# A change to a kernel

A Trainium2 kernel in raw Bass. Each change is traced through the code before it is run; then its result is given, and at the end why.

## The inputs

From the reference program:

~~~python
kernel_name = 'mk_decoder_preln_d1_seqx_r4_7ee32b'
~~~

The reference program's inputs, by name, type and shape:

~~~text
x: float32 [8, 512, 256]
ctx_1024: float32 [8, 512, 256]
L0_attn_Wq: float32 [16, 256, 16]
L0_attn_bq: float32 [16, 16]
L0_attn_Wk: float32 [16, 256, 16]
L0_attn_bk: float32 [16, 16]
L0_attn_Wv: float32 [16, 256, 16]
L0_attn_bv: float32 [16, 16]
L0_attn_Wo: float32 [256, 256]
L0_attn_bo: float32 [256]
L0_xattn_Wq: float32 [256, 256]
L0_xattn_bq: float32 [256]
L0_xattn_Wk: float32 [256, 256]
L0_xattn_bk: float32 [256]
L0_xattn_Wv: float32 [256, 256]
L0_xattn_bv: float32 [256]
L0_ffn_ln1_scale: float32 [256]
L0_ffn_ln1_shift: float32 [256]
L0_ffn_wq: float32 [256, 256]
L0_ffn_wk: float32 [256, 256]
L0_ffn_wv: float32 [256, 256]
L0_ffn_wo: float32 [256, 256]
L0_ffn_bo: float32 [256]
L0_ffn_ln2_scale: float32 [256]
L0_ffn_ln2_shift: float32 [256]
L0_ffn_gate_w: float32 [256, 8]
L0_ffn_w1: float32 [8, 256, 512]
L0_ffn_w2: float32 [8, 256, 512]
L0_ffn_w3: float32 [8, 512, 256]
~~~

## The kernel

This version passes the check below. Parts that the changes do not touch are left out, as marked.

~~~python
from contextlib import ExitStack
import concourse.bass as bass
from concourse import mybir
ALU = mybir.AluOpType
ACT = mybir.ActivationFunctionType
AX_X = mybir.AxisListType.X
F32 = mybir.dt.float32
F32R = mybir.dt.float32r
BF16 = mybir.dt.bfloat16
I32 = mybir.dt.int32
U32 = mybir.dt.uint32
P = 128
NSEQ = 8
SEQ = 512
D = 256
KC = D // P
TT = SEQ // P
NT = NSEQ * TT
H = 16
DK = D // H
HG = 4
NG = H // HG
EPS = 1e-5
MASKED = -1e30
E_N = 8
HID = 512
HC = HID // P
# ... lines 28 to 31 left out
ROW = D + 2
def wait(eng, sem, value):
    if not (isinstance(value, int) and value <= 0):
        eng.wait_ge(sem, value)
def wait_apart(eng, sem, value, passed):
    eng.wait_ge(sem, value)
    eng.sem_inc(passed, 1)
SPLIT = ((0, 0), (0, 1), (1, 0))
PRO, FIRST, MID, LAST, DRAIN = -1, 0, 1, NSEQ - 1, NSEQ
# ... lines 41 to 48 left out
def runs(kind, off):
    at = {PRO: -1, FIRST: 0, MID: 1, LAST: NSEQ - 1, DRAIN: NSEQ}[kind] + off
    return 0 <= at < NSEQ
class Turns:
    def __init__(self, hooks):
        self.jobs = [(name, off, bank) for at in sorted(hooks) for name, off, bank in hooks[at] if bank is not None]
    def count(self, kind, bank, upto=None):
# ... lines 56 to 61 left out
    def before(self, c, kind, name):
        bank = next(b for n, _, b in self.jobs if n == name)
        local = self.count(kind, bank, name)
        pro = self.count(PRO, bank)
        if kind == PRO:
            return local
        if kind == FIRST:
            return pro + local
        first = pro + self.count(FIRST, bank)
        mid = self.count(MID, bank)
        if kind == DRAIN:
            return first + mid * (NSEQ - 2) + self.count(LAST, bank) + local
        return (c - 1) * mid + (first + local)
# ... lines 75 to 81 stand in the diff
assert NU == len(KEY_UNITS)
KEY_DONE = [max(u for u, (kt, _) in enumerate(KEY_UNITS) if kt == t) + 1 for t in range(TT)]
ROW_BANKS = 3
PT_OFF = [HG * sum(SEQ - P * j for j in range(t)) for t in range(TT + 1)]
PV_AT = {1: 0, 4: 1, 7: 2, 9: 3}
VCOLS = 32
# ... lines 88 to 113 stand in the diff
    (3, 7): [("ct1", -1, 1)],
    (3, 9): [("wo0", -1, 0)],
    (3, 10): [("wo1", -1, 1), ("out", -1, None)],
# ... lines 117 to 158 stand in the diff
        sums = sb("sums", [P, TT, HG])
        ctx_tok = sb("ctx_tok", [P, TT, D])
        w_loaded = [probs[0][:, n * KC * D:(n + 1) * KC * D].rearrange("p (c n) -> p c n", c=KC) for n in range(3)]
        ctx_t = hn[:].rearrange("p t d -> p (t d)").rearrange("p (c n) -> p c n", c=KC)
        row_ps = [ctx.enter_context(nc.psum_tensor(f"{name}_row{i}", [P, SEQ], F32)) for i in range(ROW_BANKS)]
        key_ps = [ctx.enter_context(nc.psum_tensor(f"{name}_key{i}", [P, SEQ], F32)) for i in range(2)]
        ctx_ps = ctx.enter_context(nc.psum_tensor(f"{name}_ctx", [P, SEQ], F32))
        misc_ps = [ctx.enter_context(nc.psum_tensor(f"{name}_misc{i}", [P, SEQ], F32)) for i in range(2)]
# ... lines 167 to 174 stand in the diff
        max_steps, max_out = sem("max_steps"), [sem(f"max_out{i}") for i in range(2)]
# ... lines 176 to 186 stand in the diff
                row = (c, g) if runs(kind, 0) else None
                back2 = (c, g - 2) if g >= 2 else (c - 1, g + 2)
                key = back2 if runs(kind, 0 if g >= 2 else -1) else None
                back3 = (c, 0) if g == 3 else (c - 1, g + 1)
# ... lines 191 to 197 left out
        def late_hooks(c, kind, g, at, lag, flush=True):
            if lag <= at < NU:
                yield from hooks(c, kind, g, at - lag)
            if at == (NU - 1 if flush else NU):
                for step in range(NU - lag, NU):
                    yield from hooks(c, kind, g, step)
        def tiles(c):
            return bass.ds(c * TT, TT)
        with nc.Block() as block:
            @block.sync
            def _(sp):
# ... lines 209 to 213 left out
                    load_x(1, 1)
                sp.dma_start(wo[:], w["wo"].rearrange("(c p) n -> p c n", p=P)).then_inc(weights_in, 16)
                if first:
                    for src, dst in zip((w["wq"], w["wk"], w["wv"]), w_loaded):
# ... lines 218 to 227 stand in the diff
                    for src, dst in ((w["ln_scale"], ln_scale), (w["ln_shift"], ln_shift)):
                        sp.dma_start(dst[:], src.rearrange("(c p) -> p c", p=P),
                                     allow_slow_non_contiguous=True).then_inc(weights_in, 16)
                sp.dma_start(bo_row[:], w["bo"].rearrange("(o n) -> o n", o=1).to_broadcast([P, D])).then_inc(weights_in, 16)
# ... lines 232 to 234 left out
                def load_rows(c, g, parity):
                    wait_apart(sp, parts_out[parity][g // 2], (c - parity) * 16 + 32, passed["sp"])
                    wait(sp, key_scores, ((c - 1) * NG + (g + 1)) * NU)
                    for rows, order, j0 in ((q_rows, QROWS, 0), (k_rows, KROWS, 1)):
                        src = part_dram[parity, j0 + g // 2 * 2]
                        for r, part in enumerate(order):
                            sp.dma_start(rows[g][r * DK:(r + 1) * DK, :, :],
                                         src[part, (g % 2) * 64:(g % 2) * 64 + 64, :].rearrange("(h d) t -> d h t", h=HG)
                                         ).then_inc(rows_in[g], 16)
                def body(c, kind, parity):
# ... lines 245 to 248 left out
                    for g, row, key, pv in slots(c, kind):
                        for step in range(NU):
                            for job, b, bank, turn in hooks(c, kind, g, step):
                                if job[:2] == "mt":
# ... lines 253 to 256 left out
                                    sp.dma_start(q_rows[mg][SROWS:MROWS, :, :].rearrange("s h t -> s (h t)"),
                                                 max_dram[mg].rearrange("s r t -> s (r t)")).then_inc(max_in[mg], 16)
                            for job, b, bank, turn in late_hooks(c, kind, g, step, LAG_STORE, flush=False):
                                if job in PARTS:
# ... lines 261 to 273 stand in the diff
                                             x_sb[:, tiles(b), :]).then_inc(stream_out, 16)
                each_body(sp, body)
                if not first:
                    sp.wait_ge(stream_out, NSEQ * 16)
# ... lines 278 to 280 left out
            def _(pe):
# ... lines 282 to 326 left out
                def product(out, lhs, rhs, sem_=None):
                    for kc in range(KC):
                        mm = pe.matmul(out, lhs(kc), rhs(kc), start=(kc == 0), stop=(kc == KC - 1), skip_group_check=True)
                    if sem_ is not None:
                        mm.then_inc(sem_, 1)
                def body(c, kind, parity):
                    if kind == FIRST:
                        pe.wait_ge(ones_done, NG)
                    for g, row, key, pvg in slots(c, kind):
                        for step in range(NU):
# ... lines 337 to 342 left out
                            for job, b, bank, turn in hooks(c, kind, g, step):
                                if bank is None:
                                    continue
                                out, full = misc_ps[bank], misc_full[bank]
                                wait(pe, misc_free[bank], turn)
                                k = int(job[2]) if len(job) == 3 else int(job[1])
                                if job[:2] == "ut":
# ... lines 350 to 366 stand in the diff
                                    for t in range(2):
                                        split_product(out[:, t * D:(t + 1) * D], lambda kc, i: ht[i][:, kc, (2 * k + t) * P:(2 * k + t + 1) * P],
                                                      lambda kc, i: w_parts[2][i][:, kc, :], full if t == 1 else None)
                                elif job[:2] == "ct":
                                    transposes(out, [ctx_tok[:, t, k * P:(k + 1) * P] for t in range(TT)], full)
                                elif job[:2] == "wo":
                                    if k == 0:
                                        pe.wait_ge(misc_free[1], ATT_TURNS.before(c, kind, "ct1") + 1)
# ... lines 375 to 385 stand in the diff
                    n = SEQ - kt * P
                    if u == 0:
                        wait(act, pv_done, c * NG + (g - 1))
                    act.wait_ge(key_scores, (c * NG + g) * NU + (u + 1))
                    at = PT_OFF[kt] + heads[0] * n
                    act.activation(probs[g % 2][:, at:at + len(heads) * n], key_ps[(u + g) % 2][:, 0:len(heads) * n],
                                   ACT.Exp, scale=DK ** -0.5).then_inc(exp_done, 1)
                def body(c, kind, parity):
                    for g, row, key, pvg in slots(c, kind):
                        for step in range(NU):
# ... lines 396 to 433 stand in the diff
                            act.activation(ctx_raw[:], ctx_ps[:], ACT.Copy).then_inc(ctx_out, 1)
                each_body(act, body)
            @block.vector
            def _(dve):
                def ln_stats(b, n, src):
# ... lines 439 to 443 left out
                    for t in range(TT):
                        ins = dve.bn_aggr(mv[:, t, :], stats[:, t, :])
                    ins.then_inc(ln_steps, 1)
# ... lines 447 to 486 stand in the diff
                            for i in range(2):
                                dve.memset(values[i][:, :, :, DK:DK + 1], 1.0)
# ... lines 489 to 497 stand in the diff
                                n = (qt + 1) * P
# ... lines 499 to 515 stand in the diff
                                    max_to_parts(b, int(job[2]))
                                elif job == "stats1":
# ... lines 518 to 533 stand in the diff
                                    dve.wait_ge(misc_full[bank], turn + 1)
                                    src = misc_ps[bank][:].rearrange("p (t h n) -> p t h n", t=TT, h=HG)
                                    dve.reciprocal(sums[:], src[:, :, :, DK]).then_inc(sums_done, 1)
# ... lines 537 to 541 left out
                                elif job in ("wo0", "wo1"):
# ... lines 543 to 549 left out
                                    else:
                                        ys = y_sb[:, bass.ds(b * TT + 2 * k, 2), :]
                                        dve.tensor_tensor(ys, src, ys, ALU.add).then_inc(misc_free[bank], 1)
                                        dve.wait_ge(misc_free[bank], turn + 1)
                                        dve.tensor_tensor(xs, ys, xs, ALU.add).then_inc(stream_done, 1)
# ... lines 555 to 568 stand in the diff
                                for kt in range(TT):
                                    if step == KEY_DONE[kt] - 1:
                                        wait_apart(pool, exp_done, (kc_ * NG + kg) * NU + KEY_DONE[kt], passed["pool"])
                                        p = probs[kg % 2][:, PT_OFF[kt]:PT_OFF[kt + 1]].rearrange("p (h n) -> p h n", h=HG)[:, :, 0:P]
# ... lines 573 to 595 stand in the diff
    neg_mask = ctx.enter_context(nc.sbuf_tensor("neg_mask", [P, P], BF16))
    minus_half = ctx.enter_context(nc.sbuf_tensor("minus_half", [P, 1], F32))
    filled = ctx.enter_context(nc.semaphore("filled"))
    passed = {e: ctx.enter_context(nc.semaphore(f"passed_{e}")) for e in ("sp", "dve", "pool", "act")}
    with nc.Block() as block:
        @block.gpsimd
        def _(pool):
# ... lines 603 to 613 left out
    return dict(ident=ident, ident_bf=ident_bf, neg_mask=neg_mask, minus_half=minus_half, passed=passed)
CROSS_HOOKS = {
# ... lines 616 to 623 left out
    (3, 0): [("q0", 1, 0)],
    (3, 1): [("q1", 1, 1)],
    (3, 2): [("v1", 1, 1)],
}
CROSS_TURNS = Turns(CROSS_HOOKS)
CROSS_STEPS = 3
def cross_phase(nc, consts, x_sb, w, ctx_dram):
    ident, minus_half = consts["ident"], consts["minus_half"]
    with ExitStack() as ctx:
        def sb(n, shape, dt=F32):
            return ctx.enter_context(nc.sbuf_tensor(f"cross_{n}", shape, dt))
        def psum(n):
            return [ctx.enter_context(nc.psum_tensor(f"cross_{n}{i}", [P, SEQ], F32)) for i in range(2)]
        def sem(n):
            return ctx.enter_context(nc.semaphore(f"cross_{n}"))
        def pair(n, shape):
            return [sb(f"{n}_{part}", shape, F32R) for part in ("hi", "lo")]
        w_rows = [sb(f"{n}_rows", [P, KC, D]) for n in ("wq", "wk", "wv")]
        w_turned = [pair(f"{n}_turned", [P, KC, D]) for n in ("wq", "wk", "wv")]
        bq, bk, bv_row = sb("bq", [P, KC]), sb("bk", [P, KC]), sb("bv_row", [P, D])
        stats, mv = sb("stats", [P, TT, 6]), sb("mv", [P, TT, 2])
        var_eps, rstd = sb("var_eps", [P, TT]), sb("rstd", [P, TT])
        hn, ht = sb("hn", [P, TT, D]), pair("ht", [P, KC, SEQ])
# ... lines 647 to 650 left out
        values = [pair(f"values{i}", [P, TT, D]) for i in range(2)]
        row_max, minus_max = sb("row_max", [P, 2]), sb("minus_max", [P, 2])
# ... lines 653 to 655 left out
        score_ps, turn_ps, out_ps, misc_ps = psum("score"), psum("turn"), psum("out"), psum("misc")
        weights_in, w_full, w_high, w_ready = sem("weights_in"), sem("w_full"), sem("w_high"), sem("w_ready")
        turn_high, misc_high, bias_added = sem("turn_high"), [sem(f"misc_high{i}") for i in range(2)], sem("bias_added")
        ctx_loaded = [sem(f"ctx_loaded{i}") for i in range(2)]
        ln_steps, rstd_done = sem("ln_steps"), sem("rstd_done")
        scores_done, max_done, minus_done, exp_done = sem("scores_done"), sem("max_done"), sem("minus_done"), sem("exp_done")
        turn_full, turn_free, out_full, inv_done, out_free = (sem(n) for n in ("turn_full", "turn_free", "out_full", "inv_done", "out_free"))
        misc_full, misc_free = [sem(f"misc_full{i}") for i in range(2)], [sem(f"misc_free{i}") for i in range(2)]
        passed = consts["passed"]["dve"]
        W_ALL = 6 * 16
# ... lines 666 to 676 left out
        with nc.Block() as block:
# ... lines 678 to 709 left out
                def product(out, n, lhs, rhs, sem_=None):
                    for kc in range(n):
                        for a, b in SPLIT:
                            mm = pe.matmul(out, lhs(kc, a), rhs(kc, b), start=(kc == 0 and a == b), stop=(kc == n - 1 and a == 1),
                                           skip_group_check=True)
                    if sem_ is not None:
                        mm.then_inc(sem_, 1)
# ... lines 717 to 801 left out
            def _(dve):
# ... lines 803 to 808 left out
                def body(c, kind, parity):
                    for qt, score, turn_, out_ in slots(c, kind):
                        for step in range(CROSS_STEPS):
# ... lines 812 to 833 left out
                            for job, b, bank, turn in hooks(c, kind, qt, step):
# ... lines 835 to 850 left out
                                else:
# ... lines 852 to 860 left out
                                    else:
                                        dst, bias = (q_t, bq) if job[0] == "q" else (k_t, bk)
                                        hi, lo = (part[:, k, :] for part in dst[1 - parity])
                                        ins = dve.scalar_tensor_tensor(out=lo, in0=src[:], scalar=bias[:, k:k + 1], in1=hi, op0=ALU.add,
                                                                       op1=ALU.subtract)
                                    ins.then_inc(misc_free[bank], 1)
                each_body(dve, body)
            @block.gpsimd
            def _(pool):
                pool.wait_ge(weights_in, W_ALL)
                def body(c, kind, parity):
                    if runs(kind, 1):
                        b = c + 1
                        pool.wait_ge(ln_steps, b * 4 + 3)
                        pool.tensor_tensor(rstd[:], var_eps[:], minus_half[:].to_broadcast([P, TT]), ALU.pow).then_inc(rstd_done, 1)
# ... lines 876 to 887 left out
def routing_phase(nc, ctx, consts, x_sb, y_sb, w, sorted_dram, result_dram, weights):
    ident, minus_half = consts["ident"], consts["minus_half"]
# ... lines 890 to 892 left out
    ln_scale, ln_shift = keep("ln_scale", [P, KC]), keep("ln_shift", [P, KC])
    with ExitStack() as inner:
        def sb(n, shape, dt=F32):
            return inner.enter_context(nc.sbuf_tensor(f"route_{n}", shape, dt))
        def sem(n):
            return inner.enter_context(nc.semaphore(f"route_{n}"))
        def psum(n):
            return inner.enter_context(nc.psum_tensor(f"route_{n}", [P, SEQ], F32))
        gate = sb("gate", [P, KC, E_N])
        stats, mv = sb("stats", [P, TT, 6]), sb("mv", [P, TT, 2])
        var_eps, rstd = sb("var_eps", [P, TT]), sb("rstd", [P, TT])
        spare = Spare(x_sb)
        rows = [[spare.take(TT, ROW) for k in range(2)] for i in range(2)]
        ht = [spare.take(KC, SEQ) for i in range(2)]
# ... lines 907 to 926 left out
        ln_steps, rstd_done, copied = sem("ln_steps"), sem("rstd_done"), sem("copied")
# ... lines 928 to 933 left out
        passed, passed_pool = consts["passed"]["dve"], consts["passed"]["pool"]
        w_in, w_high, w_low = [sem(f"w_in{i}") for i in range(2)], sem("w_high"), sem("w_low")
# ... lines 936 to 1152 left out
    ident = consts["ident"]
# ... lines 1154 to 1156 left out
        def sb(n, shape, dt=F32):
            return [ctx.enter_context(nc.sbuf_tensor(f"expert_{n}{i}", shape, dt)) for i in range(2)]
# ... lines 1159 to 1163 left out
        def sem(n):
            return ctx.enter_context(nc.semaphore(f"expert_{n}"))
        meta = sb("meta", [P, ROW - D])
        rows, rows_t32, hidden_t = two(1, D), two(KC, P), two(HC, P)
        silu, hidden, result = two(1, HID), two(1, HID), two(1, D)
        rows, silu, hidden, result = ([b[:, 0] for b in bufs] for bufs in (rows, silu, hidden, result))
        rows_t = [sb(f"rows_t_{part}", [P, KC, P], F32R) for part in ("hi", "lo")]
        turn_ps, a_ps, b_ps, ht_ps, out_ps = psum("turn", 1), psum("a", 2), psum("b", 2), psum("ht", 1), psum("out", 2)
        passed, passed_act = consts["passed"]["pool"], consts["passed"]["act"]
# ... lines 1173 to 1305 left out
def output_phase(nc, result_dram, out_dram):
    with nc.semaphore("copied_out") as copied_out, nc.Block() as block:
        @block.sync
        def _(sp):
            for c in range(NSEQ):
                sp.dma_start(out_dram[c], result_dram[c * SEQ:(c + 1) * SEQ, :]).then_inc(copied_out, 16)
            sp.wait_ge(copied_out, NSEQ * 16)
def decoder_layer(nc, a, out_dram):
    with ExitStack() as ctx:
        x_sb = ctx.enter_context(nc.sbuf_tensor("x_sb", [P, NT, D], F32))
        sorted_dram = nc.dram_tensor("sorted_rows", (PAD_TILE + P, ROW), F32).ap()
        result_dram = nc.dram_tensor("result_rows", ((NT + 1) * P, D), F32).ap()
        consts = make_constants(nc, ctx)
        attention_phase(nc, consts, x_sb, "self", {n: a["L0_attn_" + m] for n, m in dict(
            wq="Wq", wk="Wk", wv="Wv", wo="Wo", bq="bq", bk="bk", bv="bv", bo="bo").items()}, x_dram=a["x"])
        cross_phase(nc, consts, x_sb, {n: a["L0_xattn_" + m] for n, m in dict(
            wq="Wq", wk="Wk", wv="Wv", bq="bq", bk="bk", bv="bv").items()}, a["ctx_1024"])
        with ExitStack() as moe:
            y_sb = moe.enter_context(nc.sbuf_tensor("y_sb", [P, NT, D], F32))
            attention_phase(nc, consts, x_sb, "ffn", {n: a["L0_ffn_" + m] for n, m in dict(
                wq="wq", wk="wk", wv="wv", wo="wo", bo="bo", ln_scale="ln1_scale", ln_shift="ln1_shift").items()}, y_sb=y_sb, out_dram=result_dram)
            hidden_w = [moe.enter_context(nc.sbuf_tensor(f"hidden_w_{part}", [P, 2 * E_N * KC, HID], F32R)) for part in ("hi", "lo")]
            weights = {"in": moe.enter_context(nc.semaphore("expert_weights_in")), "hidden": hidden_w,
                       "out": y_sb[:].rearrange("p (e c) d -> p e c d", e=E_N)}
            w = {n: a["L0_ffn_" + n] for n in ("gate_w", "ln2_scale", "ln2_shift", "w1", "w2", "w3")}
            tiles = routing_phase(nc, moe, consts, x_sb, y_sb, w, sorted_dram, result_dram, weights)
# ... lines 1332 to 1351 left out
~~~

## The check

Each version is built for the chip and then run in the instruction-level simulator with its race detector on. The run must end, and the outputs must be finite and agree with the reference within bounds. A version can fail by a data race, a semaphore race, a deadlock, NaN or inf, wrong values, a read of memory that it has not written, or a refusal by the build. The simulator fills memory that was never written with NaN and refuses most reads of bytes that still belong to an earlier tile.

## Change 1, to the kernel above

~~~diff
--- before.py
+++ after.py
@@ -75,7 +75,7 @@
 QROWS = (0, 0, 0, 1, 1, 2)
 KROWS = (0, 1, 2, 0, 1, 0)
 SROWS = len(QROWS) * DK
-MROWS = SROWS + 3
+MROWS = SROWS + 2
 ROW_UNITS = [(0, (0, 1, 2, 3)), (1, (0, 1)), (1, (2, 3))] + [(2, (h,)) for h in range(HG)] + [(3, (h,)) for h in range(HG)]
 KEY_UNITS = [(0, (h,)) for h in range(HG)] + [(1, (h,)) for h in range(HG)] + [(2, (0, 1)), (2, (2, 3)), (3, (0, 1, 2, 3))]
 NU = len(ROW_UNITS)
@@ -88,26 +88,26 @@
 def row_before(u, g4):
     return g4 * NU + (u - ROW_BANKS + 1 if u >= ROW_BANKS else {0: 9, 1: 10, 2: 8}[u] + 1 - NU)
 ATT_HOOKS = {
-    (0, 0): [("stats1", 1, None)],
     (0, 2): [("mx3", -1, None)],
     (0, 3): [("ut0", -1, 0)],
-    (0, 4): [("mt3", -1, 1), ("norm1", 1, None)],
-    (0, 6): [("stats2", 1, None)],
-    (0, 8): [("norm2", 1, None)],
-    (1, 0): [("ht0", 1, 0)],
-    (1, 1): [("ht1", 1, 1), ("mx0", 0, None)],
+    (0, 4): [("mt3", -1, 1)],
+    (0, 6): [("stats1", 1, None)],
+    (0, 8): [("norm1", 1, None)],
+    (0, 9): [("stats2", 1, None)],
+    (1, 0): [("norm2", 1, None)],
+    (1, 1): [("mx0", 0, None)],
     (1, 2): [("ut1", -1, 0)],
     (1, 4): [("mt0", 0, 1)],
-    (1, 6): [("q0", 1, 0)],
-    (1, 8): [("k0", 1, 1)],
-    (1, 9): [("bias", 1, None)],
-    (2, 0): [("q1", 1, 0)],
-    (2, 1): [("mx1", 0, None)],
-    (2, 2): [("ut2", -1, 0)],
+    (1, 8): [("ht0", 1, 0)],
+    (1, 9): [("ht1", 1, 1)],
+    (2, 1): [("mx1", 0, None), ("q0", 1, 0)],
     (2, 3): [("mt1", 0, 1)],
-    (2, 6): [("k1", 1, 1)],
+    (2, 5): [("k0", 1, 1), ("q1", 1, 0)],
+    (2, 8): [("ut2", -1, 0)],
+    (2, 9): [("bias", 1, None), ("k1", 1, 1)],
     (3, 0): [("v0", 1, 0)],
-    (3, 1): [("mx2", 0, None), ("v1", 1, 1)],
+    (3, 1): [("mx2", 0, None)],
+    (3, 2): [("v1", 1, 1)],
     (3, 3): [("ut3", -1, 0)],
     (3, 4): [("mt2", 0, 1)],
     (3, 6): [("ct0", -1, 0)],
@@ -117,42 +117,40 @@
 }
 ATT_TURNS = Turns(ATT_HOOKS)
 PARTS = ("q0", "k0", "q1", "k1")
-LAG_ACT, LAG_SPLIT, LAG_STORE = 1, 2, 4
+LAG_ACT, LAG_SPLIT, LAG_STORE = 0, 1, 4
 def attention_phase(nc, consts, x_sb, name, w, x_dram=None, y_sb=None, out_dram=None):
     first = x_dram is not None
     ident, ident_bf, neg_mask, minus_half = consts["ident"], consts["ident_bf"], consts["neg_mask"], consts["minus_half"]
     part_dram = nc.dram_tensor(f"{name}_parts", (2, 4, 3, P, SEQ), BF16).ap()
-    max_dram = nc.dram_tensor(f"{name}_max", (NG, 3, HG * TT, P), BF16).ap()
+    max_dram = nc.dram_tensor(f"{name}_max", (NG, 2, HG * TT, P), BF16).ap()
     with ExitStack() as ctx:
         def sb(n, shape, dt=F32):
             return ctx.enter_context(nc.sbuf_tensor(f"{name}_{n}", shape, dt))
+        sems = []
         def sem(n):
-            return ctx.enter_context(nc.semaphore(f"{name}_{n}"))
+            sems.append(nc.alloc_semaphore(name=f"{name}_{n}"))
+            return sems[-1]
         def pair(n, shape):
             return [sb(f"{n}_{part}", shape, F32R) for part in ("hi", "lo")]
         w_parts = [pair(n, [P, KC, D]) for n in ("wq", "wk", "wv")]
         wo = sb("wo", [P, KC, D])
         bo_row = sb("bo_row", [P, D])
-        if first:
-            bq, bk = sb("bq", [P, KC]), sb("bk", [P, KC])
-            bv_row = sb("bv_row", [P, D])
-        else:
+        bias = sb("bias", [P, 3, KC])
+        bv_wide = sb("bv_wide", [P, KC, P])
+        if not first:
             ln_scale, ln_shift = sb("ln_scale", [P, KC]), sb("ln_shift", [P, KC])
         stats, mv = sb("stats", [P, TT, 6]), sb("mv", [P, TT, 2])
         var_eps, rstd = sb("var_eps", [P, TT]), sb("rstd", [P, TT])
         rstd2 = None if first else sb("rstd2", [P, TT])
         hn = sb("hn", [P, TT, D])
         ht = pair("ht", [P, KC, SEQ])
-        proj32 = [sb(f"proj32_{i}", [P, SEQ]) for i in range(2)]
         rest32 = [sb(f"rest32_{i}", [P, SEQ]) for i in range(2)]
         parts = [sb(f"parts_{n}", [P, 3, SEQ], BF16) for n in PARTS]
         q_rows = [sb(f"q_rows{g}", [MROWS, HG, SEQ], BF16) for g in range(NG)]
         k_rows = [sb(f"k_rows{g}", [MROWS, HG, SEQ], BF16) for g in range(NG)]
         maxes = [sb(f"maxes{i}", [P, HG, TT]) for i in range(2)]
-        max_rest = sb("max_rest", [P, HG * TT])
-        max_bf = sb("max_bf", [P, HG * TT], BF16)
-        max_parts = sb("max_parts", [P, P])
-        max_rows = sb("max_rows", [3 * HG * TT, P], BF16)
+        max_parts = sb("max_parts", [P, P], BF16)
+        max_rows = sb("max_rows", [2 * HG * TT, P], BF16)
         probs = [sb(f"probs{i}", [P, PT_OFF[TT]]) for i in range(2)]
         values = [sb(f"values{i}", [P, TT, H, VCOLS]) for i in range(2)]
         ctx_raw = sb("ctx_raw", [P, SEQ])
@@ -167,8 +165,9 @@
         weights_in = sem("weights_in")
         x_in = [sem(f"x_in{i}") for i in range(2)] if first else None
         setup_done, ones_done = sem("setup_done"), sem("ones_done")
-        ln_steps, rstd_done, resid_done = sem("ln_steps"), sem("rstd_done"), sem("resid_done")
-        proj_done, split_done, low_done = sem("proj_done"), sem("split_done"), sem("low_done")
+        ln_steps, rstd_done, resid_done, less_mean = sem("ln_steps"), sem("rstd_done"), sem("resid_done"), sem("less_mean")
+        norm_done = ln_steps if first else sem("norm_done")
+        part_high, mid_done, low_done = sem("part_high"), sem("mid_done"), sem("low_done")
         parts_out = [[sem(f"parts_out{i}{half}") for half in range(2)] for i in range(2)]
         rows_in = [sem(f"rows_in{g}") for g in range(NG)]
         row_scores, row_max = sem("row_scores"), sem("row_max")
@@ -176,11 +175,14 @@
         max_in = [sem(f"max_in{g}") for g in range(NG)]
         key_scores, exp_done, mask_done = sem("key_scores"), sem("exp_done"), sem("mask_done")
         pv_done, ctx_out, sums_done = sem("pv_done"), sem("ctx_out"), sem("sums_done")
-        LN_ALL = 4 if first else 8
+        LN_ALL, POWS = (4, 1) if first else (7, 2)
         W_ALL = 16 * (11 if first else 7)
         passed = consts["passed"]
         misc_full, misc_free = [sem(f"misc_full{i}") for i in range(2)], [sem(f"misc_free{i}") for i in range(2)]
-        w_high, ht_high, ht_low = sem("w_high"), sem("ht_high"), sem("ht_low")
+        w_high, ht_high = sem("w_high"), sem("ht_high")
+        w_scaled = None if first else sem("w_scaled")
+        fold_steps = sem("fold_steps")
+        BIAS_FULL, BIAS_DONE, FOLD_FULL = (0, 1, 2) if first else (1, 2, 3)
         stream_done, stream_out = (None, None) if first else (sem("stream_done"), sem("stream_out"))
         def slots(c, kind):
             for g in range(NG):
@@ -218,10 +220,9 @@
                         for kc in range(KC):
                             sp.dma_start(dst[:, kc, :].rearrange("p (h k) -> p h k", h=H),
                                          src[:, kc * P:(kc + 1) * P, :].rearrange("h p k -> p h k")).then_inc(weights_in, 16)
-                    for src, dst in ((w["bq"], bq), (w["bk"], bk)):
-                        sp.dma_start(dst[:], src.rearrange("(c g) k -> (g k) c", c=KC),
+                    for n, src in enumerate((w["bq"], w["bk"], w["bv"])):
+                        sp.dma_start(bias[:, n, :], src.rearrange("(c g) k -> (g k) c", c=KC),
                                      allow_slow_non_contiguous=True).then_inc(weights_in, 16)
-                    sp.dma_start(bv_row[:], w["bv"].rearrange("(o h) k -> o (h k)", o=1).to_broadcast([P, D])).then_inc(weights_in, 16)
                 else:
                     for src, dst in zip((w["wq"], w["wk"], w["wv"]), w_loaded):
                         sp.dma_start(dst, src.rearrange("(c p) n -> p c n", p=P)).then_inc(weights_in, 16)
@@ -261,13 +262,11 @@
                                     store_parts(b, PARTS.index(job), 1 - parity)
                         if g < 2 and runs(kind, 0):
                             load_rows(c, g + 2, parity)
-                        if g >= 2 and runs(kind, 1) and not (kind == PRO and g == 2):
+                        if g >= 2 and runs(kind, 1):
                             load_rows(c + 1, g - 2, 1 - parity)
                         for job, b, bank, turn in late_hooks(c, kind, g, NU, LAG_STORE, flush=False):
                             if job in PARTS:
                                 store_parts(b, PARTS.index(job), 1 - parity)
-                                if kind == PRO and job == "k0":
-                                    load_rows(0, 0, 0)
                             elif job == "out" and not first:
                                 sp.wait_ge(stream_done, (b + 1) * 2)
                                 sp.dma_start(out_dram[bass.ds(b * SEQ, SEQ), :].rearrange("(t p) d -> p t d", p=P),
@@ -350,17 +349,17 @@
                                     pe.wait_ge(ctx_out, b * NG + (k + 1))
                                     transposes(out, [ctx_raw[:, t * P:(t + 1) * P] for t in range(TT)], full)
                                 elif job[:2] == "mt":
-                                    pe.wait_ge(max_steps, (b * NG + (k + 1)) * 4)
-                                    pe.transpose(out[:, 0:P], max_parts[:], ident[:]).then_inc(full, 1)
+                                    pe.wait_ge(max_steps, (b * NG + (k + 1)) * 2)
+                                    pe.transpose(out[:].bitcast(BF16)[:, 0:P], max_parts[:], ident_bf[:]).then_inc(full, 1)
                                 elif job[:2] == "ht":
                                     if k == 0:
                                         pe.wait_ge(ln_steps, (b + 1) * LN_ALL)
                                     transposes(out, [hn[:, t, k * P:(k + 1) * P] for t in range(TT)], full)
                                 elif job[0] in "qk":
                                     if kind == PRO and job == "q0":
-                                        pe.wait_ge(setup_done, 1 + 3)
+                                        pe.wait_ge(setup_done, 1 + 3 + 1)
                                     if job == "q0":
-                                        pe.wait_ge(ht_low, (b + 1) * 2)
+                                        pe.wait_ge(misc_free[1], ATT_TURNS.before(c, kind, "ht1") + 1)
                                     wt = w_parts["qk".index(job[0])]
                                     split_product(out[:], lambda kc, i: wt[i][:, kc, k * P:(k + 1) * P], lambda kc, i: ht[i][:, kc, :], full)
                                 elif job[0] == "v":
@@ -375,11 +374,23 @@
                                     for t in range(2):
                                         product(out[:, t * D:(t + 1) * D], lambda kc: ctx_t[:, kc, (2 * k + t) * P:(2 * k + t + 1) * P],
                                                 lambda kc: wo[:, kc, :], full if t == 1 else None)
+                pe.wait_ge(weights_in, W_ALL)
+                if not first:
+                    for n in range(3):
+                        for k in range(KC):
+                            for kc in range(KC):
+                                mm = pe.matmul(ctx_ps[:, n * KC + k:n * KC + k + 1], w_loaded[n][:, kc, k * P:(k + 1) * P],
+                                               ln_shift[:, kc:kc + 1], start=(kc == 0), stop=(kc == KC - 1), skip_group_check=True)
+                    mm.then_inc(fold_steps, 1)
+                pe.wait_ge(fold_steps, BIAS_DONE)
+                product(ctx_ps[:, 0:D], lambda kc: bv_wide[:, kc, :], lambda kc: wo[:, kc, :], fold_steps)
                 each_body(pe, body)
             @block.scalar
             def _(act):
                 act.wait_ge(weights_in, W_ALL)
                 for n in range(3):
+                    if not first:
+                        act.wait_ge(w_scaled, 1 + n + 1)
                     act.activation(w_parts[n][0][:], w_loaded[n], ACT.Copy).then_inc(w_high, 1)
                 def exp_unit(c, g, u):
                     kt, heads = KEY_UNITS[u]
@@ -396,38 +407,23 @@
                             if key:
                                 exp_unit(*key, step)
                             for job, b, bank, turn in late_hooks(c, kind, g, step, LAG_ACT):
-                                if job == "norm2" and not first:
-                                    act.wait_ge(rstd_done, b * 2 + 2)
-                                    for t in range(TT):
-                                        ins = act.activation(hn[:, t, :], y_sb[:, b * TT + t, :], ACT.Copy, scale=rstd2[:, t:t + 1])
-                                    ins.then_inc(ln_steps, 1)
-                                if bank is None or job[:2] in ("ut", "wo") or job[0] == "v":
+                                if bank is None or job[:2] in ("ut", "wo"):
                                     continue
                                 k = int(job[2]) if len(job) == 3 else int(job[1])
                                 act.wait_ge(misc_full[bank], turn + 1)
                                 src, free = misc_ps[bank], misc_free[bank]
                                 if job[:2] == "mt":
-                                    act.activation(max_rows[:], src[0:3 * HG * TT, 0:P], ACT.Copy).then_inc(free, 1)
+                                    act.activation(max_rows[:], src[:].bitcast(BF16)[0:2 * HG * TT, 0:P], ACT.Copy).then_inc(free, 1)
                                 elif job[:2] == "ht":
-                                    if first:
-                                        act.activation(proj32[k][:], src[:], ACT.Copy).then_inc(free, 1)
-                                    else:
-                                        act.activation(proj32[k][:], src[:], ACT.Identity, scale=ln_scale[:, k:k + 1],
-                                                       bias=ln_shift[:, k:k + 1]).then_inc(free, 1)
-                                    wait_apart(act, free, turn + 1, passed["act"])
-                                    act.activation(ht[0][:, k, :], proj32[k][:], ACT.Copy).then_inc(ht_high, 1)
+                                    act.activation(ht[0][:, k, :], src[:], ACT.Copy).then_inc(ht_high, 1)
+                                elif job[0] == "v":
+                                    act.activation(values[1 - parity][:, 2 * k:2 * k + 2, :, 0:DK],
+                                                   src[:].rearrange("p (t h n) -> p t h n", t=2, h=H), ACT.Copy).then_inc(free, 1)
                                 elif job[:2] == "ct":
                                     act.activation(ctx_t[:, k, :], src[:], ACT.Copy).then_inc(free, 1)
                                 else:
                                     j = PARTS.index(job)
-                                    wait(act, low_done, b * 4 + (j - 1))
-                                    if first:
-                                        bias = (bq if job[0] == "q" else bk)[:, k:k + 1]
-                                        act.activation(proj32[j % 2][:], src[:], ACT.Identity, bias=bias).then_inc(proj_done, 1)
-                                        act.activation(parts[j][:, 0, :], src[:], ACT.Identity, bias=bias).then_inc(free, 1)
-                                    else:
-                                        act.activation(proj32[j % 2][:], src[:], ACT.Copy).then_inc(proj_done, 1)
-                                        act.activation(parts[j][:, 0, :], src[:], ACT.Copy).then_inc(free, 1)
+                                    act.activation(parts[j][:, 0, :], src[:], ACT.Identity, bias=bias[:, j % 2, k:k + 1]).then_inc(part_high, 1)
                         if pvg:
                             pc, pg = pvg
                             act.wait_ge(pv_done, pc * NG + (pg + 1))
@@ -447,40 +443,23 @@
                     dve.wait_ge(ln_steps, base + 2)
                     dve.tensor_scalar(var_eps[:], mv[:, :, 1], EPS, None, ALU.add).then_inc(ln_steps, 1)
                 def ln_apply(b, n, src, dst):
-                    dve.wait_ge(rstd_done, b * (LN_ALL // 4) + (n + 1))
+                    dve.wait_ge(rstd_done, b * POWS + (n + 1))
                     for t in range(TT):
                         ins = dve.tensor_scalar(dst(t), src(t), mv[:, t, 0:1], rstd[:, t:t + 1], ALU.subtract, ALU.mult)
-                    ins.then_inc(ln_steps, 1)
+                    ins.then_inc(norm_done, 1)
                 def split(b, bank, turn, j):
-                    dve.wait_ge(misc_free[bank], turn + 1)
-                    dve.tensor_tensor(rest32[j % 2][:], proj32[j % 2][:], parts[j][:, 0, :], ALU.subtract).then_inc(split_done, 1)
-                    dve.wait_ge(split_done, (b * 4 + j) * 2 + 1)
-                    dve.tensor_copy(parts[j][:, 1, :], rest32[j % 2][:]).then_inc(split_done, 1)
-                def take_values(b, bank, turn, k, parity):
-                    dve.wait_ge(misc_full[bank], turn + 1)
-                    out = values[parity][:, 2 * k:2 * k + 2, :, 0:DK]
-                    src = misc_ps[bank][:].rearrange("p (t h n) -> p t h n", t=2, h=H)
-                    if first:
-                        for t in range(2):
-                            ins = dve.tensor_tensor(out[:, t], src[:, t], bv_row[:].rearrange("p (h n) -> p h n", h=H), ALU.add)
-                    else:
-                        ins = dve.tensor_copy(out, src)
-                    ins.then_inc(misc_free[bank], 1)
+                    dve.wait_ge(part_high, b * 4 + (j + 1))
+                    wait(dve, low_done, b * 4 + (j - 1))
+                    dve.scalar_tensor_tensor(out=rest32[j % 2][:], in0=misc_ps[bank][:], scalar=bias[:, j % 2, j // 2:j // 2 + 1],
+                                             in1=parts[j][:, 0, :], op0=ALU.add, op1=ALU.subtract).then_inc(misc_free[bank], 1)
                 def max_to_parts(b, g):
                     g4 = b * NG + g
                     mflat = maxes[g % 2][:].rearrange("p h t -> p (h t)")
                     m = HG * TT
                     dve.wait_ge(row_max, (g4 + 1) * NU)
-                    dve.tensor_scalar(max_bf[:], mflat, -1.0, None, ALU.mult).then_inc(max_steps, 1)
-                    dve.wait_ge(max_steps, g4 * 4 + 1)
-                    dve.tensor_copy(max_parts[:, 0:m], max_bf[:])
-                    dve.scalar_tensor_tensor(out=max_rest[:], in0=mflat, scalar=-1.0, in1=max_bf[:],
-                                             op0=ALU.mult, op1=ALU.subtract).then_inc(max_steps, 1)
-                    dve.wait_ge(max_steps, g4 * 4 + 2)
-                    dve.tensor_copy(max_bf[:], max_rest[:]).then_inc(max_steps, 1)
-                    dve.wait_ge(max_steps, g4 * 4 + 3)
-                    dve.tensor_copy(max_parts[:, m:2 * m], max_bf[:])
-                    dve.tensor_tensor(max_parts[:, 2 * m:3 * m], max_rest[:], max_bf[:], ALU.subtract).then_inc(max_steps, 1)
+                    dve.tensor_copy(max_parts[:, 0:m], mflat).then_inc(max_steps, 1)
+                    dve.wait_ge(max_steps, g4 * 2 + 1)
+                    dve.tensor_tensor(max_parts[:, m:2 * m], mflat, max_parts[:, 0:m], ALU.subtract).then_inc(max_steps, 1)
                 def body(c, kind, parity):
                     for g, row, key, pvg in slots(c, kind):
                         if kind == PRO and g == 1:
@@ -489,9 +468,21 @@
                                 dve.memset(values[i][:, :, :, DK + 1:VCOLS], 0.0)
                             dve.memset(max_parts[:], 0.0).then_inc(setup_done, 1)
                             dve.wait_ge(setup_done, 1)
+                            dve.wait_ge(weights_in, W_ALL)
+                            if not first:
+                                dve.wait_ge(fold_steps, BIAS_FULL)
+                                dve.tensor_copy(bias[:].rearrange("p n k -> p (n k)"), ctx_ps[:, 0:3 * KC]).then_inc(w_scaled, 1)
+                                for n in range(3):
+                                    for kc in range(KC):
+                                        ins = dve.tensor_scalar(w_loaded[n][:, kc, :], w_loaded[n][:, kc, :], ln_scale[:, kc:kc + 1], None, ALU.mult)
+                                    ins.then_inc(w_scaled, 1)
+                                dve.wait_ge(w_scaled, 1)
+                            dve.tensor_copy(bv_wide[:], bias[:, 2, :].unsqueeze(2).to_broadcast([P, KC, P])).then_inc(fold_steps, 1)
                             for n in range(3):
                                 dve.wait_ge(w_high, n + 1)
                                 dve.tensor_tensor(w_parts[n][1][:], w_loaded[n], w_parts[n][0][:], ALU.subtract).then_inc(setup_done, 1)
+                            dve.wait_ge(fold_steps, FOLD_FULL)
+                            dve.tensor_tensor(bo_row[:], ctx_ps[:, 0:D], bo_row[:], ALU.add).then_inc(setup_done, 1)
                         for step in range(NU):
                             if row:
                                 qt, heads = ROW_UNITS[step]
@@ -499,17 +490,14 @@
                                 dve.wait_ge(row_scores, (c * NG + g) * NU + (step + 1))
                                 dve.tensor_reduce(maxes[g % 2][:, heads[0]:heads[-1] + 1, qt],
                                                   row_ps[step % ROW_BANKS][:, 0:len(heads) * n].rearrange("p (h n) -> p h n", n=n),
-                                                  AX_X, ALU.max).then_inc(row_max, 1)
+                                                  AX_X, ALU.max, negate=True).then_inc(row_max, 1)
                             for job, b, bank, turn in late_hooks(c, kind, g, step, LAG_SPLIT):
                                 if job in PARTS:
                                     split(b, bank, turn, PARTS.index(job))
                                 elif job[:2] == "ht":
                                     k = int(job[2])
                                     dve.wait_ge(ht_high, b * 2 + (k + 1))
-                                    dve.tensor_tensor(ht[1][:, k, :], proj32[k][:], ht[0][:, k, :], ALU.subtract).then_inc(ht_low, 1)
-                            for job, b, bank, turn in late_hooks(c, kind, g, step, LAG_ACT):
-                                if job in ("v0", "v1"):
-                                    take_values(b, bank, turn, int(job[1]), 1 - parity)
+                                    dve.tensor_tensor(ht[1][:, k, :], misc_ps[bank][:], ht[0][:, k, :], ALU.subtract).then_inc(misc_free[bank], 1)
                             for job, b, bank, turn in hooks(c, kind, g, step):
                                 xt = (lambda t: x_sb[:, b * TT + t, :])
                                 if job[:2] == "mx":
@@ -518,16 +506,18 @@
                                     if first:
                                         wait_apart(dve, x_in[1 - parity], (b - (1 - parity)) * 8 + 16, passed["dve"])
                                     ln_stats(b, 0, xt)
-                                elif job == "norm1":
+                                elif job == "norm1" and kind == PRO:
                                     if first:
                                         ln_apply(b, 0, xt, lambda t: hn[:, t, :])
                                     else:
                                         ln_apply(b, 0, xt, lambda t: y_sb[:, b * TT + t, :])
                                 elif job == "stats2" and not first:
+                                    wait_apart(dve, rstd_done, b * 2 + 1, passed["dve"])
+                                    wait_apart(dve, ln_steps, b * LN_ALL + 3, passed["dve"])
                                     dve.tensor_tensor(var_eps[:], mv[:, :, 1], rstd[:], ALU.mult).then_inc(ln_steps, 1)
+                                    dve.wait_ge(ln_steps, b * LN_ALL + 4)
+                                    dve.tensor_tensor(var_eps[:], var_eps[:], rstd[:], ALU.mult).then_inc(ln_steps, 1)
                                     dve.wait_ge(ln_steps, b * LN_ALL + 5)
-                                    dve.tensor_tensor(var_eps[:], var_eps[:], rstd[:], ALU.mult).then_inc(ln_steps, 1)
-                                    dve.wait_ge(ln_steps, b * LN_ALL + 6)
                                     dve.tensor_scalar(var_eps[:], var_eps[:], EPS, None, ALU.add).then_inc(ln_steps, 1)
                                 elif job[:2] == "ut":
                                     k = int(job[2])
@@ -555,14 +545,11 @@
                 each_body(dve, body)
             @block.gpsimd
             def _(pool):
+                for n, rows in enumerate(k_rows):
+                    pool.memset(rows[SROWS:MROWS, :, :], 1.0).then_inc(ones_done, 1)
+                    pool.wait_ge(ones_done, n + 1)
                 def body(c, kind, parity):
                     for g, row, key, pvg in slots(c, kind):
-                        if kind == PRO and g == 1:
-                            pool.wait_ge(rstd_done, LN_ALL // 4)
-                            for n, rows in enumerate(k_rows):
-                                pool.memset(rows[SROWS:MROWS, :, :], 1.0).then_inc(ones_done, 1)
-                                pool.wait_ge(ones_done, n + 1)
-                            pool.wait_ge(weights_in, W_ALL)
                         for step in range(NU):
                             if key:
                                 kc_, kg = key
@@ -573,23 +560,37 @@
                                         pool.affine_select(out=p, in_=p, compare_op=ALU.is_ge, fill=0.0, base=0,
                                                            pattern=[[0, HG], [1, P]], channel_multiplier=-1).then_inc(mask_done, 1)
                             for job, b, bank, turn in hooks(c, kind, g, step):
-                                n_ln = LN_ALL // 4
                                 if job == "norm1":
                                     pool.wait_ge(ln_steps, b * LN_ALL + 3)
                                     pool.tensor_tensor(rstd[:], var_eps[:], minus_half[:].to_broadcast([P, TT]), ALU.pow).then_inc(rstd_done, 1)
+                                    if kind != PRO:
+                                        pool.tensor_tensor(hn[:], x_sb[:, tiles(b), :], mv[:, :, 0:1].to_broadcast([P, TT, D]),
+                                                           ALU.subtract).then_inc(less_mean, 1)
+                                        wait_apart(pool, rstd_done, b * POWS + 1, passed["pool"])
+                                        wait_apart(pool, less_mean, b, passed["pool"])
+                                        dst = hn[:] if first else y_sb[:, tiles(b), :]
+                                        pool.tensor_tensor(dst, hn[:], rstd[:].unsqueeze(2).to_broadcast([P, TT, D]), ALU.mult).then_inc(norm_done, 1)
                                 elif job == "norm2" and not first:
-                                    pool.wait_ge(ln_steps, b * LN_ALL + 7)
+                                    pool.wait_ge(ln_steps, b * LN_ALL + 6)
                                     pool.tensor_tensor(rstd2[:], var_eps[:], minus_half[:].to_broadcast([P, TT]), ALU.pow).then_inc(rstd_done, 1)
+                                    wait_apart(pool, norm_done, b + 1, passed["pool"])
+                                    wait_apart(pool, rstd_done, b * 2 + 2, passed["pool"])
+                                    pool.tensor_tensor(hn[:], y_sb[:, tiles(b), :], rstd2[:].unsqueeze(2).to_broadcast([P, TT, D]),
+                                                       ALU.mult).then_inc(ln_steps, 1)
                                 elif job == "bias":
-                                    pool.wait_ge(ln_steps, (b + 1) * LN_ALL)
+                                    pool.wait_ge(setup_done, 1 + 3 + 1)
+                                    wait_apart(pool, ln_steps, (b + 1) * LN_ALL, passed["pool"])
                                     r = (x_sb if first else y_sb)[:, tiles(b), :]
                                     pool.tensor_tensor(r, r, bo_row[:].unsqueeze(1).to_broadcast([P, TT, D]), ALU.add).then_inc(resid_done, 1)
                             for job, b, bank, turn in late_hooks(c, kind, g, step, LAG_SPLIT):
                                 if job in PARTS:
                                     j = PARTS.index(job)
-                                    pool.wait_ge(split_done, (b * 4 + j) * 2 + 2)
+                                    wait_apart(pool, misc_free[bank], turn + 1, passed["pool"])
+                                    pool.tensor_copy(parts[j][:, 1, :], rest32[j % 2][:]).then_inc(mid_done, 1)
+                                    pool.wait_ge(mid_done, b * 4 + (j + 1))
                                     pool.tensor_tensor(parts[j][:, 2, :], rest32[j % 2][:], parts[j][:, 1, :], ALU.subtract).then_inc(low_done, 1)
                 each_body(pool, body)
+        nc.clear_and_free_semaphores(sems)
 def make_constants(nc, ctx):
     ident = ctx.enter_context(nc.sbuf_tensor("ident", [P, P], F32))
     ident_bf = ctx.enter_context(nc.sbuf_tensor("ident_bf", [P, P], BF16))
~~~

### Trace

1. The diff, in order.
 - MROWS goes from 99 to 98.
 - ATT_HOOKS is rescheduled: stats, norm, ht, q, k, bias, v1, ut2.
 - LAG_ACT becomes 0 and LAG_SPLIT becomes 1.
 - `max_dram` and `max_rows` shrink to two parts, and `max_parts` becomes BF16.
 - Semaphores come from `alloc_semaphore`, with one clear at the end.
 - `bias` and `bv_wide` replace bq, bk and bv_row. proj32, max_rest and max_bf go.
 - New counters: less_mean, norm_done, part_high, mid_done, w_scaled, fold_steps.
 - SP: bias loads change, and the PRO exception for `load_rows` goes.
 - PE: bf16 mt transpose, a shift fold, and a product into `ctx_ps`.
 - ACT: ht, v and part copies straight from PSUM.
 - DVE: setup fold, negated max, new split.
 - Pool: early ones, both norms, middle part.

2. Weight counts. First phase: wo 1, wq/wk/wv 3×2, bias 3, bo 1, which is 11. The other phase has 1+3+2+1 = 7. Both match `W_ALL`.

3. Can the setup deadlock? With `first`, DVE writes `bv_wide` (fold_steps 1), PE waits for 1 and its product makes 2, and DVE waits for `FOLD_FULL` 2. Otherwise PE's shift matmuls make 1, DVE copies bias and makes 2, PE waits for 2 and makes 3. DVE reaches this at PRO g=1. Slot 0 before it holds only stats1, norm1 and stats2, which need Pool, not PE. ACT waits for w_scaled 2, 3, 4; DVE gives 1+3 and then waits for w_high. No cycle.

4. Does scaling in place overwrite weights that PE still reads? DVE first waits for `fold_steps, BIAS_FULL`, which is on the last fold matmul; the Trainium skill (TensorE page) says matmuls complete in program order. DVE also waits for `w_scaled, 1` before `bv_wide`, so PE's product overwrites `ctx_ps` only after the bias copy. Each fold column is closed before the next start clears the bank's bits, which leaves data intact. Later `probs[0]` and `ctx_ps` writes follow PE's `setup_done, 1 + 3 + 1` at PRO q0.

5. Algebra. hnᵀ·scale+shift times W equals hn·(scale·W) + shift·W. `ln_scale[:, kc:kc+1]` scales input rows, and bias is formed from unscaled W. Value bias passes through a normalised softmax, so bv·wo belongs in `bo_row`. The layout (g k) c matches wo's (c p). Pool's residual add waits for setup_done 5.

6. LN counts. With `first`, three from stats and one norm make 4. Otherwise ln_steps runs 3, then stats2 gives 4, 5, 6, then norm2 gives 7; Pool waits for b*7+6. rstd_done grows by POWS. less_mean is skipped for b=0, so after b=1 it is 1 and after b=7 it is 7, matching the wait for b. norm_done in the second phase is b+1, from DVE at b=0 and Pool after.

7. Can Pool's `hn` write at (0,8) hit `ctx_t`, the same bytes, still read by wo1 at (3,10)? DVE waits for wo1's misc_full in the previous body before stats1 at (0,6), and Pool waits for that stats1 through `ln_steps, b * LN_ALL + 3`. Closed. The next mv write follows too: PE's ht waits for LN_ALL, DVE waits for ht_high, then come the next stats. stats2 rewrites var_eps only after `rstd_done, b * 2 + 1`. norm2 reuses hn after `norm_done, b + 1`.

8. Bank turns. Bank 0: ut0, ut1, ht0, q0, q1, ut2, v0, ut3, ct0, wo0. Bank 1: mt3, mt0, ht1, mt1, k0, k1, v1, mt2, ct1, wo1. Each job frees once: ht and q/k by DVE, v, mt and ct by ACT, ut and wo by DVE. q1 at (2,5) needs q0's free, issued by DVE at (2,2). v1 at (3,2) needs k1's, at (2,10). q0 also waits for ht1's turn, which is `before("ht1")+1` = 1 in PRO. With lag 0 the flush range(11, 11) is empty; with lag 1, step 10 yields hooks 9 and then 10. No job is lost or doubled.

9. ut2 moved to (2,8): can ACT overwrite `ctx_raw` while it is read? ACT's copy waits for pv_done of that slot. PV_AT places the last piece at step 9, after ut2 in PE order. Completion order of matmuls closes it.

10. Splits. ACT gives part_high in the order q0, k0, q1, k1, and the hook at (2,5) lists k0 before q1. DVE reads the same bank after part_high, so the two engines do not collide. For j=2 it waits for low_done 4b+1, the q0 job, which used the same `rest32[0]`; for j=3, 4b+2. Pool copies the middle after misc_free, then waits for mid_done before the subtraction. Could ACT overwrite `parts[j]` under an earlier DMA store? PE at slot 2 works on rows whose loads follow `parts_out[parity][1]`, before q0 at (2,1). PE's exact rows wait is in left-out lines; this store order is unchanged.

11. Stores and loads. q0 is stored at step 5, k0 and q1 at step 9, and k1 in the flush at NU. `load_rows(0, 0)` after PRO slot 2 therefore finds both half-0 stores issued. Its key wait is negative and skipped. For a middle c it asks for key scores (c,0), produced in slot 2.

12. Maxima. `negate=True` gives −max. Its bf16 part and the remainder occupy columns 0:16 and 16:32. max_steps grows by 2, matching PE. Rows 96:98 start at a quadrant, and the ones cover 2 rows. The rounding shift is common to numerator and sum, so it cancels. `max_parts` reuse: after mt0 at (1,4), DVE consumes row scores 5 to 10 before mx1 at (2,1), so the transpose has completed. The bf16 transpose writes 128 dense elements from an aligned start, the legal case in the Trainium skill (PSUM page), and ACT reads 32 written rows.

13. Values. ACT writes `values[1 - parity]` at (3,0) after v0's misc_full. The last reader of that buffer, pv (c−1,3), was in slot 2, earlier on PE. DVE's memset covers other columns.

14. Legality and space. Pool operands are all SBUF. The split has one PSUM tensor input. SBUF shrinks: two proj32 tiles and bv_row outweigh `bv_wide` and bias.

15. Semaphore clearing: `nc.clear_and_free_semaphores(sems)` stands after the Block. Is it ordered with the next phase's first increments on reused numbers? All waits of this phase lie inside the Block; the printed code does not show how the clear is fenced, and the Trainium skill does not say. This remains a modest semaphore-race risk, not a finding.

16. Weighing: no count, bank or buffer fault was found. The riskiest access is Pool's write of `hn` over `ctx_t`, closed by `pool.wait_ge(ln_steps, b * LN_ALL + 3)` behind DVE's wo1 wait. The forecast is a pass, with the bulk clear as the main doubt.

Verdict before the run: it passes the check (chance of passing: 80 in 100).

### Result

The version failed with a semaphore race.

~~~text
SemaphoreRace: SP (I-5257) increments semaphore 105:cross_weights_in from 0 to 16 but is not ordered after Pool (I-5253), which cleared it: on hardware the increment may land before that and be discarded.
~~~

## Trying a fix

Step 15 found this: Pool's I-5253 is the clear from `nc.clear_and_free_semaphores(sems)`, and SP's I-5257 raises reused number 105, `cross_weights_in`, unordered after it. Repair must hold every engine until the clear is done; one barrier in `attention_phase` covers both calls.

~~~diff
--- before.py
+++ after.py
@@ -592,4 +592,5 @@
                 each_body(pool, body)
         nc.clear_and_free_semaphores(sems)
+        nc.all_engine_barrier()
 def make_constants(nc, ctx):
     ident = ctx.enter_context(nc.sbuf_tensor("ident", [P, P], F32))
~~~

Pool reaches the barrier only after its clear, and SP passes it only once Pool has arrived, so the increment of `cross_weights_in` comes later. The same holds after the second attention phase. The bulk clear and all counts stay as they are. The remaining risks are that the barrier call is not accepted in this form, or that a fault in the cross, routing or ffn phase was hidden behind this stop. Chance of passing: 85 in 100.

The patched version passed the check.

The run confirms that the barrier orders the clear before the increment, with the bulk clear kept; the patched version was not run on a chip. It cures the fault. "Step 15 found this" says too much, since that step named the place and called it no finding. "Repair must hold every engine" asks too much: engines that use a reused number have to be held. Any overlap of their next work with the clear is given up. The "ffn" call has the same slip and runs the same barrier.

## Why change 1 failed

An increment on a reused semaphore has to be ordered after its clear: the message states this, and the Trainium skill (architecture overview) says that engines run in parallel and synchronise only through semaphores. Before the change each semaphore was entered on `ctx` through `nc.semaphore`, a form that passed. A chip could be harmed (not run): with the 16 discarded, `pool.wait_ge(weights_in, W_ALL)`, W_ALL being 96, would never be met if the loads, which are in left-out lines, add up to just 96.

The trace in hindsight. Step 15 reached the place, asked about "the next phase's first increments on reused numbers", and then left it as "a modest semaphore-race risk, not a finding". Step 16 ranked it below a pass, in effect trusting an unseen fence after the clear.

The printed code already showed the clear outside the Block, with no wait or barrier printed between it and `cross_phase`, which allocates `weights_in` through `nc.semaphore`. The step never asked which engine runs the clear or which runs the first increment.

A smaller gap: step 12 closes the reuse of `max_parts` through the row scores of slot 1, yet those scores order PE's transpose only because matmuls complete in program order, which the step did not say.

To carry over. When a change clears semaphores whose numbers are used again, name the engine that clears and the engine that first increments a reused number, and find the wait or barrier after the clear that orders them; the end of the preceding Block comes before the clear and cannot do it.
